# A change to a kernel

A Trainium2 kernel in raw Bass. Each change is traced through the code before it is run; then its result is given, and at the end why.

## The inputs

From the reference program:

~~~python
kernel_name = 'mk_gnn_resnorm_d2_gnn_r16_06e600'
~~~

The reference program's inputs, by name, type and shape:

~~~text
x: float32 [3125, 128]
src: int32 [100000]
dst: int32 [100000]
L0_gnn_W_self1: float32 [128, 128]
L0_gnn_W_neigh1: float32 [128, 128]
L0_gnn_b1: float32 [128]
L0_gnn_W_self2: float32 [128, 128]
L0_gnn_W_neigh2: float32 [128, 128]
L0_gnn_b2: float32 [128]
L1_gnn_W_pre0: float32 [256, 128]
L1_gnn_b_pre0: float32 [128]
L1_gnn_W_post0: float32 [1664, 128]
L1_gnn_b_post0: float32 [128]
L1_gnn_W_lin0: float32 [128, 128]
L1_gnn_b_lin0: float32 [128]
L1_gnn_ln_w0: float32 [128]
L1_gnn_ln_b0: float32 [128]
L1_gnn_W_pre1: float32 [256, 128]
L1_gnn_b_pre1: float32 [128]
L1_gnn_W_post1: float32 [1664, 128]
L1_gnn_b_post1: float32 [128]
L1_gnn_W_lin1: float32 [128, 128]
L1_gnn_b_lin1: float32 [128]
L1_gnn_ln_w1: float32 [128]
L1_gnn_ln_b1: float32 [128]
~~~

## The kernel

This version passes the check below. Parts that the changes do not touch are left out, as marked.

~~~python
import concourse.bass as bass
from concourse import mybir
from contextlib import ExitStack
F32 = mybir.dt.float32
I32 = mybir.dt.int32
BF16 = mybir.dt.bfloat16
F16 = mybir.dt.float16
ALU = mybir.AluOpType
ACT = mybir.ActivationFunctionType
AX = mybir.AxisListType
P = 128
F = 128
N = 3125
E = 100000
NB = 125
NT = N // NB
WIN = 7
# ... lines 18 to 20 left out
SAMPLE = 200
NS = E // SAMPLE
RUN_ROWS = [(0, 112), (112, P - 1)]
NEXT_ROWS = [(0, 112), (112, P - 2)]
NG = 5
GT = NT // NG
BATCHES = [range(0, NT // 2), range(NT // 2, NT)]
BIG = 3.0e38
# ... lines 29 to 46 stand in the diff
MAX_DEGREE = HALO
REST = 392
WINDOWS = REST // WIN
# ... lines 50 to 56 left out
GROUPS = [range(4 * g, min(4 * g + 4, NT)) for g in range(-(-NT // 4))]
PAIRS = (NT + 1) // 2
NSLOT = len(GROUPS) * PAIRS
SELECT_BANKS = [4, 6]
# ... lines 61 to 88 left out
SCANNED = [range(s * REST // NSLOT, (s + 1) * REST // NSLOT) for s in range(NSLOT)]
# ... lines 90 to 106 left out
OUT_LAG = 3
PRE = GT
SCAN0 = 4 * WIN
def gnn_kernel(nc, x, src, dst, w_self1, w_neigh1, b1, w_self2, w_neigh2, b2,
# ... lines 111 to 113 left out
    with ctx:
        def sb(name, shape, dt=F32):
            return ctx.enter_context(nc.sbuf_tensor(name, shape, dt))
        def sem(name):
            return ctx.enter_context(nc.semaphore(name))
# ... lines 119 to 130 left out
        X = sb("X", [P, NT, F])
        H = sb("H", [P, NT, F])
        C = sb("C", [P, NT, F])
        Y = sb("Y", [P, NT, F])
        MS = sb("MS", [P, 2, NT, F])
# ... lines 136 to 139 left out
        A = sb("A", [P, 2, NT, P], BF16)
        S = sb("S", [P, RING * 4 * PART * P], BF16)
        pick = S[:].rearrange("p (r b a d) -> p r b a d", r=RING, b=4, a=PART)
        picked = S[:, 0:2 * NT * P].rearrange("p (s q) -> p s q", s=2)
        scanned = sb("scanned", [P, 2 * WIN * 3 * F])
        rowsf = scanned[:]
        rows = rowsf[:, 0:2 * WIN * F].rearrange("p (w s f) -> p w s f", w=2, s=WIN)
        histf = rowsf[:, 2 * WIN * F:]
# ... lines 148 to 163 left out
        vectors = sb("vectors", [P, NV, F])
        ident = sb("ident", [P, P])
        ones = sb("ones", [P, P])
        lift = sb("lift", [P, F], BF16)
        limit = sb("limit", [P, 1])
        runm = sb("runm", [P, 3, P])
        cin = sb("cin", [P, 2, P + 1])
# ... lines 171 to 177 stand in the diff
        flagI = sb("flagI", [1, 1], I32)
        lhs = rowsf[:, 0:2 * GT * P].rearrange("p (a b) -> p a b", a=2)
        lhs_ext = rowsf[:, 0:3 * 2 * P].rearrange("p (a b) -> p a b", a=3)
        lhs_u = rowsf[:, 6 * P:9 * P].rearrange("p (a b) -> p a b", a=3)
        staged = rowsf[:, 9 * P:9 * P + 2 * GT * F].rearrange("p (s t f) -> p s t f", s=2, f=F)
        o = 9 * P + 2 * GT * F
        bn = rowsf[:, o:o + 2 * GT * 6].rearrange("p (t c) -> p t c", c=6)
# ... lines 185 to 205 stand in the diff
        o += P * PT // 2
        assert o <= 2 * WIN * F
        hf, cf, yf = (t[:].rearrange("p a b -> p (a b)") for t in (H, C, Y))
        msf = MS[:].rearrange("p m a f -> p (m a f)")
        stdf = STD.rearrange("p a f -> p (a f)")
        WIDE = HALO + STEPS
        dstI = hf.bitcast(I32)[:, 0:WIDE + 1]
        ints1 = hf.bitcast(I32)[:, WIDE + 8:2 * WIDE + 8]
        kposI = hf.bitcast(I32)[:, 2 * WIDE + 8:2 * WIDE + STEPS + 8]
        jsliceI = hf.bitcast(I32)[:, 2 * WIDE + STEPS + 8:2 * WIDE + STEPS + 8 + NT * PER_BLOCK]
        dstF = cf[:, 0:STEPS + 2]
        restart = cf[:, STEPS + 2:2 * STEPS + 2]
# ... lines 218 to 225 stand in the diff
        srcI = sf.bitcast(I32)[:, 0:WIDE]
        srcF = sf[:, WIDE:2 * WIDE]
        highF = sf[:, 2 * WIDE:3 * WIDE]
        keys = [sf[:, 3 * WIDE + i * WIDE // 2:3 * WIDE + (i + 1) * WIDE // 2].bitcast(F16) for i in range(2)]
        assert 4 * WIDE <= RING * 2 * PART * P
        same = [big[:, i * KEYS * STEPS // 2:(i + 1) * KEYS * STEPS // 2].bitcast(F16)
                .rearrange("p (m k) -> p m k", m=KEYS) for i in range(2)]
        sampI = msf.bitcast(I32)[0:1, 0:NS]
        sampF = msf[0:1, NS:2 * NS]
# ... lines 235 to 246 stand in the diff
        chunks = [ai[:, o:o + SAMPLE] for o in
                  [w * per_slot + P // 2 + i * SAMPLE for w in range(2) for i in range(in_a)]]
# ... lines 249 to 256 stand in the diff
        rstd = RSTD[:, 3 * GT:4 * GT]
        half_up, half_down, last_k, run_first = (tiny[:, i:i + 1] for i in (34, 35, 33, 32))
        at = [cf[:, i * STEPS:(i + 1) * STEPS] for i in range(4)] + \
            [yf[:, i * STEPS:(i + 1) * STEPS] for i in range(4)] + \
# ... lines 261 to 266 left out
        ps = ctx.enter_context(nc.psum_tensor("ps", [P, 8, 512], F32))
        acc = ps[:, 0:5]
        turn = ps[:, 5:7]
        turnf = turn.rearrange("p a b -> p (a b)")
        turn_u = ps[:, 7]
        consts = sem("consts")
# ... lines 273 to 280 left out
        dve_chain = sem("dve_chain")
        small_mm = sem("small_mm")
        pe_go = sem("pe_go")
        found = sem("found")
        wchunks_in = sem("wchunks_in")
        chunks_in = [sem("chunks_in0"), sem("chunks_in1")]
        aligned_in = [sem(f"aligned_in{j}") for j in range(COLS)]
        aligned_turned = sem("aligned_turned")
        windows_taken = sem("windows_taken")
# ... lines 290 to 293 left out
        act_ask = sem("act_ask")
        act_did = sem("act_did")
# ... lines 296 to 303 stand in the diff
        picks_made = sem("picks_made")
        counts_made = sem("counts_made")
        a_stored = [sem("a_stored0"), sem("a_stored1")]
        a_in = [sem("a_in0"), sem("a_in1")]
        parts_ready = sem("parts_ready")
# ... lines 309 to 363 left out
        zeroed = sem("zeroed")
# ... lines 365 to 401 left out
        def _(sp):
# ... lines 403 to 418 left out
            sp.dma_start(X[0:NB], x.rearrange("(b p) f -> p b f", p=NB)).then_inc(x_in, 16)
# ... lines 420 to 422 left out
            sp.dma_start(records[P * STEPS * REC:].rearrange("(p q) -> p q", p=P), recpad).then_inc(rec_out, 16)
            sp.dma_start(history[P * STEPS:P * STEPS + 1, :], fix[0:1, 0, :]).then_inc(zero_row, 16)
            sp.dma_start(rest_history[ZERO_ROW:ZERO_ROW + 1, :], fix[0:1, 0, :]).then_inc(zero_row, 16)
# ... lines 426 to 429 left out
            sp.dma_start(lift[NB + 1:NB + 2, :], fill_rows[1:2, 0:F]).then_inc(lift_in, 16)
# ... lines 431 to 443 left out
            def store_history(r):
                z = general
                sp.wait_ge(z.start, r + 1)
                with sp.Fori(0, NIT) as it:
                    for w in range(2):
                        sp.wait_ge(z.scan_ops, it * (4 * WIN) + (SCAN0 + 2 * WIN * (2 * NIT * r + w + 1)))
                        sp.dma_start(hist_general[:, bass.ds((it * 2 + w) * (WIN * 2 * F), WIN * 2 * F)],
                                     histf[:, w * WIN * 2 * F:(w + 1) * WIN * 2 * F]).then_inc(z.stored[w], 16)
# ... lines 452 to 478 left out
            def general_sums(g):
                with sp.If(flagged(sp)):
                    if g < 2:
                        sp.wait_ge(table_ready, g + 1)
                        sp.dma_start(by_block(tables[0]), (X, H)[g][:]).then_inc(table_in, 16)
# ... lines 484 to 498 left out
            for l in range(2):
# ... lines 500 to 515 left out
                if l == 1:
                    sp.wait_ge(xh_ready, 1)
                    sp.dma_start(x_plus_h, X[:].rearrange("p a f -> p (a f)")).then_inc(xh_out, 16)
# ... lines 519 to 523 left out
            for g in range(NG):
                sp.wait_ge(out_ready, g + 1)
                sp.dma_start(out[g * GT * NB:(g + 1) * GT * NB, :].rearrange("(b p) f -> p b f", p=NB),
                             Y[0:NB, g * GT:(g + 1) * GT, :]).then_inc(out_stored, 16)
            sp.wait_ge(out_stored, 16 * NG)
        @block.scalar
        def _(act):
# ... lines 531 to 553 left out
            def count_up_to(values, n, tiles):
                asked[0] += 1
                act.wait_ge(act_ask, asked[0])
# ... lines 557 to 564 left out
                act.sem_inc(act_did, 1)
# ... lines 566 to 571 left out
            act.sem_inc(counted, 2)
# ... lines 573 to 575 left out
            for w in range(2):
                act.dma_start(counts[0, :, 0:P], A[:, w, 0, :]).then_inc(a_stored[w], 16)
                act.wait_ge(a_stored[w], 16)
            def function(o, i, func):
                asked[0] += 1
                act.wait_ge(act_ask, asked[0])
                nc.scalar.activation(o, i, func).then_inc(act_did, 1)
# ... lines 583 to 591 left out
            def finish_part(b, slot, q):
                if q == 0:
                    act.wait_ge(picks_made, b + 1)
# ... lines 595 to 597 left out
                if q == 0:
                    act.dma_start(picks_v[:, bass.ds(b, 1), :].rearrange("p b q -> p (b q)"), picked[:, slot])\
                        .then_inc(a_stored[slot], 16)
                if q == NG - 1:
                    act.wait_ge(counts_made, b * NG + NG)
                    act.dma_start(counts_v[:, bass.ds(b, 1), :].rearrange("p b q -> p (b q)"), a)\
                        .then_inc(a_stored[slot], 16)
            def make_block(b, slot, first=False):
                act.wait_ge(summed, b + 1)
# ... lines 607 to 614 stand in the diff
                if not first:
                    take_sums(0, b - 1, 2 + 1 - slot, F)
            def load_block(b, slot):
                act.dma_start(A[:, slot].rearrange("p a d -> p (a d)"),
                              counts_v[:, bass.ds(b, 1), :].rearrange("p b q -> p (b q)")).then_inc(a_in[slot], 16)
            def sums(k, width):
                act.wait_ge(parts_ready, k + 1)
# ... lines 622 to 653 left out
            def operands_of(z, l, b):
# ... lines 655 to 659 left out
                nc.scalar.copy(operands[:, 3], tile((X, H)[l][:], b)).then_inc(z.means, 1)
# ... lines 661 to 697 left out
            def post(l):
                def copy_u(b, t):
                    act.wait_ge(lin_turned, b + (NT * l + 1))
                    act.wait_ge(lin_product, b + (NT * l - 1 + PRE))
                    nc.scalar.copy(lhs_u[:, SLOT[t % GT], :], turn_u[:, 0:P]).then_inc(lin_copied, 1)
# ... lines 703 to 732 left out
                if l == 1:
                    root(second_root(NG - 2))
# ... lines 735 to 744 stand in the diff
            for q in range(NG):
                finish_part(NT - 1, 0, q)
            take_sums(0, NT - 1, 2, F)
            for w in range(2):
                act.wait_ge(a_stored[w], 16 * (1 + 2 * ((NT + 1 - w) // 2)))
# ... lines 750 to 765 left out
        def _(pool):
            nc.gpsimd.memset(ident[:], 0.0).then_inc(pool_chain, 1)
            nc.gpsimd.memset(shift, 0.0).then_inc(pool_chain, 1)
# ... lines 769 to 779 stand in the diff
            pool.wait_ge(pool_chain, 4)
            nc.gpsimd.affine_select(out=ident[:], in_=ident[:], compare_op=ALU.not_equal, fill=1.0,
                                    base=0, pattern=[[-1, P]], channel_multiplier=1).then_inc(consts, 1)
            nc.gpsimd.affine_select(out=shift, in_=shift, compare_op=ALU.not_equal, fill=1.0,
                                    base=1, pattern=[[-1, P]], channel_multiplier=1).then_inc(consts, 1)
            nc.gpsimd.affine_select(out=wrap, in_=wrap, compare_op=ALU.not_equal, fill=1.0,
                                    base=-(NB - 1), pattern=[[P, P]], channel_multiplier=1)\
                .then_inc(consts, 1)
            nc.gpsimd.affine_select(out=limit[:], in_=limit[:], compare_op=ALU.not_equal, fill=200.0,
                                    base=-NB, pattern=[[0, 1]], channel_multiplier=1).then_inc(pool_chain, 1)
            pool.wait_ge(pool_chain, 5)
            nc.gpsimd.affine_select(out=limit[:], in_=limit[:], compare_op=ALU.not_equal, fill=200.0,
# ... lines 792 to 798 stand in the diff
            for i, tiles in enumerate(BATCHES):
                pool.wait_ge(found, 2 * i + 2)
# ... lines 801 to 805 left out
            windows = records.rearrange("(n c) -> n c", c=REC)
            pool.wait_ge(rec_ready, 2)
            pool.wait_ge(rec_out, 32)
            for j in range(COLS):
# ... lines 810 to 826 stand in the diff
                nc.gpsimd.indirect_dma_start(
                    out=fix[:, 0, :], out_offset=None, in_=table,
# ... lines 829 to 841 left out
            def gather_all(r, landed, table):
                z = general
                pool.wait_ge(z.start, r + 1)
                with pool.Fori(0, NIT) as it:
                    for w in range(2):
                        pool.wait_ge(z.staged, it * 2 + (2 * (NIT + 1) * r + w + 1))
                        pool.sem_inc(pool_opened, 1)
# ... lines 849 to 875 left out
            nc.gpsimd.iota(r_kI, pattern=[[1, STEPS]], base=0, channel_multiplier=0).then_inc(rest_consts, 1)
# ... lines 877 to 879 left out
            nc.gpsimd.affine_select(out=r_shift, in_=r_shift, compare_op=ALU.not_equal, fill=1.0,
                                    base=1, pattern=[[-1, P]], channel_multiplier=1).then_inc(rest_consts, 1)
            nc.gpsimd.affine_select(out=r_wrap, in_=r_wrap, compare_op=ALU.not_equal, fill=1.0,
                                    base=-(NB - 1), pattern=[[P, P]], channel_multiplier=1)\
# ... lines 884 to 895 left out
        def _(pe):
            pe.sem_inc(product, 1)
            pe.sem_inc(tallied, 2)
# ... lines 899 to 901 left out
            pe.wait_ge(consts, 10)
            pe.wait_ge(pe_go, 1)
            nc.tensor.matmul(acc[:, 0, 0:NS], ones[0:1, :], sampF, start=True, stop=True).then_inc(small_mm, 1)
            pe.wait_ge(pe_go, 2)
            nc.tensor.matmul(acc[:, 3, 0:P], tiny[:, 4:5].to_broadcast([P, P]), ident[:],
                             start=True, stop=True).then_inc(small_mm, 1)
            pe.wait_ge(pe_go, 3)
# ... lines 909 to 918 stand in the diff
                for a in range(a0, a1):
                    for c in range(3):
                        m = nc.tensor.matmul(acc[:, bank, 0:width], A[0:NB, slot, a, :], XS[0:NB, a, c, 0:width],
# ... lines 922 to 955 stand in the diff
            pe.wait_ge(counts_made, NT * NG)
            add_block(0, NT - 1, 2, 0, F, 0, NT)
            pe.wait_ge(weights_in, 16 * 24)
            def sums(k, width):
                pe.wait_ge(parts_ready, k + 1)
# ... lines 961 to 992 left out
            def select(l, s):
                n = l * NSLOT + s
                bank, blocks = SELECT_BANKS[n % 2], GROUPS[slot_group(s)]
# ... lines 996 to 1006 left out
            def lift_absent(l, s):
                n = l * NSLOT + s
                bank, blocks = SELECT_BANKS[n % 2], GROUPS[slot_group(s)]
# ... lines 1010 to 1016 left out
            def main_scan(l):
# ... lines 1018 to 1026 left out
                def unit(b, q):
                    if b == 0 and q == 0:
                        pe.wait_ge(parts_ready, k + 1)
# ... lines 1030 to 1095 left out
            def dense(k, d, sources, rhs, at, gate=None):
# ... lines 1097 to 1099 left out
                for g in range(NG):
                    for q in range(n):
# ... lines 1102 to 1111 left out
                        c0, c1, first, final = at[q]
# ... lines 1113 to 1139 left out
        def _(dve):
            v = nc.vector
            chain = [0]
            link_sem = [dve_chain]
            general_links = [0]
            def link(ins):
# ... lines 1146 to 1156 stand in the diff
                return vectors[:, i, :].unsqueeze(1).to_broadcast([P, n, F])
            link(v.memset(dstI, -1))
            link(v.memset(srcI, 0))
            dve.sem_inc(padded, 1)
            link(v.memset(X[96:P], 0.0))
# ... lines 1162 to 1165 left out
            dve.sem_inc(onehots, 1)
# ... lines 1167 to 1175 left out
            link(v.memset(operands[0:1, 1], BIG))
            link(v.memset(absent, 0.0))
            link(v.memset(lift[:], 0.0))
# ... lines 1179 to 1185 stand in the diff
            link(v.tensor_scalar(limits, limits, -ROUND, None, ALU.add))
            link(v.scalar_tensor_tensor(limits, limits, float(NB - SPAN), sliceI, ALU.mult, ALU.add))
            link(v.scalar_tensor_tensor(limits, wcnt, float(SLICE - 1), limits, ALU.mult, ALU.add))
            link(v.tensor_copy(NODE, nodeI))
            link(v.tensor_copy(iota_c, jcodeI))
            link(v.tensor_copy(iota_s, jcodeI[:, 0:P].unsqueeze(2).to_broadcast([P, P, PT])))
            link(v.tensor_copy(slice_base, jsliceI))
            dve.wait_ge(samples_in, 16)
            link(v.tensor_copy(sampF, sampI))
            dve.sem_inc(pe_go, 1)
            dve.wait_ge(small_mm, 1)
# ... lines 1197 to 1204 stand in the diff
            dve.sem_inc(found, 1)
            dve.wait_ge(src_in, 16 * 5)
            own = dstI[:, HALO:WIDE]
            link(v.tensor_copy(srcF, srcI))
            link(v.tensor_scalar(highF, srcF, 1.0 / NB, -0.5 + 0.5 / NB, ALU.mult, ALU.add))
# ... lines 1210 to 1215 left out
            def find_chunks(i):
                at = slice(BATCHES[i][0], BATCHES[i][-1] + 1)
                dve.wait_ge(act_did, i + 1)
                link(v.tensor_scalar(CHUNK[:, at], CNT[:, at], 0.5, NS / 2 - 1, ALU.mult, ALU.add))
                link(v.tensor_scalar(CHUNK[:, at], CHUNK[:, at], 0.0, None, ALU.max))
                link(v.tensor_copy(chunkI[:, at], CHUNK[:, at]))
# ... lines 1222 to 1236 stand in the diff
                far = back - back % 2 + 2 * (m - 1)
                start = k[:, HALO - far:HALO - far + 1]
                return bass.AP(start.tensor, start.offset, [list(start.ap[0]), [2, m], [1, STEPS]])
            own_key = keys[0][:, HALO:WIDE]
            batches = []
            for first in (2, 1):
# ... lines 1243 to 1254 left out
            while m > 1:
                half = m // 2
# ... lines 1257 to 1272 left out
            fresh, inner, whole, kfirst, base = (tiny[:, i:i + 1] for i in (24, 25, 4, 26, 27))
# ... lines 1274 to 1280 left out
            dve.sem_inc(pe_go, 1)
# ... lines 1282 to 1288 left out
            dve.wait_ge(small_mm, 2)
# ... lines 1290 to 1293 left out
            def parts(t, at, rest):
# ... lines 1295 to 1299 left out
                link(v.tensor_tensor(p2, rest, p1, ALU.subtract))
            parts(X[:], 0, C[:])
            dve.wait_ge(act_did, 4)
            link(v.tensor_scalar(CNT, CNT, 0.5, SAMPLE / 2, ALU.mult, ALU.add))
            link(v.scalar_tensor_tensor(LE, CHUNK, float(SAMPLE), CNT, ALU.mult, ALU.add))
            dve.sem_inc(pe_go, 1)
# ... lines 1306 to 1315 stand in the diff
            link(v.tensor_scalar(HAS, M0, 0.0, None, ALU.is_gt))
            link(v.tensor_scalar(CNT, LE, -1.0 - P * STEPS, None, ALU.add))
            link(v.tensor_tensor(CNT, CNT, HAS, ALU.mult))
            link(v.tensor_scalar(CNT, CNT, float(P * STEPS), None, ALU.add))
            link(v.tensor_copy(endI, CNT))
            link(v.tensor_scalar(CNT, LE, -1.0, 0.0, ALU.add, ALU.max))
            link(v.tensor_copy(lastI, CNT))
            link(v.tensor_scalar(DEGC, M0, 1.0, None, ALU.max))
# ... lines 1324 to 1378 stand in the diff
            link(v.reciprocal(ATT, LOGD))
            link(v.tensor_scalar(ATT, ATT, avg, None, ALU.mult))
# ... lines 1381 to 1387 left out
            def front(z, l, b):
                dve.wait_ge(z.means, b + (NT * l + 1))
                v.tensor_tensor(operands[:, 0], operands[:, 0], operands[:, 1], ALU.add)
                v.scalar_tensor_tensor(operands[:, 2], tile(STD, b), RDEG[:, bass.ds(b, 1)], operands[:, 2],
                                       ALU.mult, ALU.subtract).then_inc(z.varied, 1)
# ... lines 1393 to 1442 left out
            def scan(r, n, kind):
# ... lines 1444 to 1448 left out
                with dve.Fori(0, NIT) as it:
                    for w in range(2):
# ... lines 1451 to 1454 left out
                        for s in range(WIN):
                            done = it * (4 * WIN) + (SCAN0 + 4 * WIN * NIT * r + 2 * WIN * w + 2 * s - 1)
                            last = hist[:, w, s - 1, :] if s else hist[:, 1 - w, WIN - 1, :]
# ... lines 1458 to 1469 left out
            def general_sums(g):
# ... lines 1471 to 1473 left out
                with dve.If(flagged(dve)):
# ... lines 1475 to 1488 left out
                    for w in range(2):
                        dve.wait_ge(a_stored[w], 16 * (1 + 2 * ((NT + 1 - w) // 2)))
# ... lines 1491 to 1606 left out
            dve.sem_inc(parts_ready, 1)
# ... lines 1608 to 1629 left out
            def take_top(l, s):
# ... lines 1631 to 1633 left out
                bank = SELECT_BANKS[n % 2]
                dve.wait_ge(selected, n + 1)
                if i == 0:
                    v.tensor_copy(top[:, :, 0:cols], ps[:, bank:bank + 2, 0:cols]).then_inc(topped, 1)
# ... lines 1638 to 1645 left out
            def take_low(l, s):
# ... lines 1647 to 1649 left out
                bank = SELECT_BANKS[n % 2]
                dve.wait_ge(lifted, n + 1)
                if i == 0:
                    v.tensor_copy(low[:, :, 0:cols], ps[:, bank:bank + 2, 0:cols]).then_inc(lowered, 1)
# ... lines 1654 to 1672 left out
            def scan_row(l, i):
# ... lines 1674 to 1680 left out
                last = hist[:, w, s - 1, :] if s else hist[:, 1 - w, WIN - 1, :]
# ... lines 1682 to 1688 left out
                v.scalar_tensor_tensor(hist[:, w, s, F:2 * F], last[:, F:2 * F], col, rows[:, w, s, :],
                                       ALU.subtract, ALU.min).then_inc(main.scan_ops, 1)
            def main_scan(l):
# ... lines 1692 to 1701 left out
                for s in range(NSLOT):
                    take_top(l, s)
                    half = len(SCANNED[s]) // 2
# ... lines 1705 to 1711 left out
                    if s < NG:
                        square_parts(s)
                        if s == NG - 1:
                            dve.sem_inc(parts_ready, 1)
# ... lines 1716 to 1718 left out
            def post(l):
# ... lines 1720 to 1726 left out
                def tile_step(b, t, j, mark, need):
# ... lines 1728 to 1731 left out
                    if j is not None:
                        bank = (t - OUT_LAG) % GT
# ... lines 1734 to 1814 left out
            for l, inp in ((0, X), (1, H)):
                d = f"pre{l}"
                def split(g):
                    v.tensor_tensor(tiles(C[:], g), acc[:, :, 0:F], over_n(V_BPRE[l], GT), ALU.add)\
                        .then_inc(evac, 1)
                    v.tensor_copy(tiles(Y[:], g), acc[:, :, F:2 * F]).then_inc(evac, 1)
# ... lines 1821 to 1847 left out
~~~

## The check

Each version is built for the chip and then run in the instruction-level simulator with its race detector on. The run must end, and the outputs must be finite and agree with the reference within bounds. A version can fail by a data race, a semaphore race, a deadlock, NaN or inf, wrong values, a read of memory that it has not written, or a refusal by the build. The simulator fills memory that was never written with NaN and refuses most reads of bytes that still belong to an earlier tile. The race detector takes semaphore waits and drains, with what follows from them, as order. Queue order serves between TensorE's matmuls and transposes, except in the row-tile case below; on another engine it does not order a compute instruction's write after an earlier compute instruction's read, whatever the distance. It also counts as data races, when nothing orders them, two engines on one PSUM bank and 32-partition quadrant, reads included; two matmuls from different row tiles of one tiling mode into one bank and quadrant; and two Pool instructions in which different Q7 cores both read or both write the same 16 partitions, the cores being counted from each operand's start partition. A wait on an engine's compute instruction covers its earlier compute instructions. Most reads of SBUF or PSUM bytes last written under another tensor's name are refused, padding included.

## Change 1, to the kernel above

~~~diff
--- before.py
+++ after.py
@@ -29,18 +29,19 @@
 OUT_OF_RANGE = 1.0e6
 EPS = 1.0e-5
 assert NB * NT == N and STEPS % (2 * WIN) == 0 and P * STEPS >= E and E % SAMPLE == 0 and NG * GT == NT
-SLICE = 9
-PER_BLOCK = 14
-PIECES = PER_BLOCK // 2
+SLICE = 6
+PER_BLOCK = 21
+STEP = 3
+PIECES = PER_BLOCK // STEP
 SPAN = PER_BLOCK * SLICE
-WT = 3
+WT = 2
 CODES = NT * SLICE
-CODES_PAD = CODES + CODES % 2
 WINDOW = WT * P
 COLS = -(-NT * PER_BLOCK // P)
-TURN_BANKS = [[4, 5, 6], [4, 5, 6], [7, 2, 3]]
+TURN_BANKS = [([4, 5, 6], 0), ([4, 5, 6], 1), ([7, 2, 3], 0), ([7, 2, 3], 1), ([4, 5, 6], 0)]
 REC = 3
-assert NB <= SPAN <= P and PER_BLOCK % 2 == 0 and PIECES % 2 == 1 and PIECES == NG + 2 and 2 * CODES <= 512
+assert NB <= SPAN <= P and PER_BLOCK % STEP == 0 and PIECES % 2 == 1 and PIECES == NG + 2
+assert STEP * CODES <= 512 and CODES < 256 and CODES % 2 == 0 and len(TURN_BANKS) == COLS
 REC_PAD = WINDOW
 FLAG_FROM = 0.5
 HALO = 64
@@ -171,7 +172,7 @@
         fix = sb("fix", [P, 2, 2 * F])
         small = sb("small", [P, 16, NT])
         tiny = sb("tiny", [P, 48])
-        slices = sb("slices", [P, 9 * COLS])
+        slices = sb("slices", [P, 4 * COLS])
         stats = sb("stats", [P, 2, GT, 2])
         icol = sb("icol", [P, 5, NT], I32)
         fixI = sb("fixI", [P, 2], I32)
@@ -185,21 +186,23 @@
         squares = MS[:].rearrange("p m a f -> p (m a f)")[:, 0:2 * WIN * F]\
             .rearrange("p (w s f) -> p w s f", w=2, s=WIN)
         keep = A[:].rearrange("p s a d -> p (s a d)").bitcast(F32)[:, 0:STEPS]
-        PT = 2 * WT
+        PT = STEP * WT
         hot_s = histf[:, 0:PT * P].bitcast(BF16).rearrange("p (h c t) -> p h c t", h=2, t=PT)
         o = PT * P
-        hot_c = histf[:, o:o + PT * CODES_PAD].bitcast(BF16).rearrange("p (t c) -> p t c", c=CODES_PAD)
-        o = CHUNKS_TO = max(o + PT * CODES_PAD, 11 * SAMPLE)
-        iota_c = histf[:, o:o + CODES_PAD // 2].bitcast(F16)
-        o += CODES_PAD // 2
+        plain_s = histf[:, o:o + PT * P].bitcast(BF16).rearrange("p (h c t) -> p h c t", h=2, t=PT)
+        o += PT * P
+        hot_c = histf[:, o:o + PT * CODES].bitcast(BF16).rearrange("p (h t c) -> p h t c", h=2, c=CODES)
+        o = CHUNKS_TO = max(o + PT * CODES, 11 * SAMPLE)
+        iota_c = histf[:, o:o + CODES // 2].bitcast(BF16)
+        o += CODES // 2
         assert o <= 2 * WIN * 2 * F
         shift = rowsf[:, 0:P]
         wrap = rowsf[:, P:2 * P]
         o = 2 * P
-        jcodeI = rowsf.bitcast(I32)[:, o:o + CODES_PAD]
-        o += CODES_PAD
-        sliceI = rowsf.bitcast(I32)[:, o:o + 2 * COLS]
-        o += 2 * COLS
+        jcodeI = rowsf.bitcast(I32)[:, o:o + CODES]
+        o += CODES
+        sliceI = rowsf.bitcast(I32)[:, o:o + COLS]
+        o += COLS
         slice_base = rowsf[:, o:o + NT * PER_BLOCK]
         o += NT * PER_BLOCK
         iota_s = rowsf[:, o:o + P * PT // 2].bitcast(F16).rearrange("p (c t) -> p c t", t=PT)
@@ -218,8 +221,9 @@
         ends = cf[:, 2 * STEPS + 2:3 * STEPS + 2]
         kpos = cf[:, 3 * STEPS + 2:4 * STEPS + 2]
         n = NT * PER_BLOCK * WT
-        codes, heavy = (hf[:, i * n:(i + 1) * n].rearrange("p (s t) -> p s t", t=WT) for i in range(2))
-        lows = hf[:, 2 * n:2 * n + n // 2].bitcast(F16).rearrange("p (s t) -> p s t", t=WT)
+        codes = hf[:, 0:n].bitcast(BF16).rearrange("p (s t u) -> p s t u", t=WT, u=2)
+        lows = hf[:, n:n + n // 2].bitcast(F16).rearrange("p (s t) -> p s t", t=WT)
+        heavy = hf[:, n + n // 2:2 * n].bitcast(BF16).rearrange("p (s t) -> p s t", t=WT)
         sf = S[:].bitcast(F32)
         aligned = sf[:, 0:COLS * WINDOW * REC].rearrange("p (j q) -> p j q", j=COLS)
         assert COLS * WINDOW * REC <= RING * 2 * PART * P and n % 2 == 0
@@ -235,12 +239,15 @@
         samples = msf[:, 2 * NS:3 * NS]
         rec = msf[:, 3 * NS:3 * NS + REC * STEPS].rearrange("p (k c) -> p k c", c=REC)
         o = 3 * NS + REC * STEPS
-        wchunks = msf.bitcast(I32)[:, o:o + 2 * COLS * SAMPLE].rearrange("p (j k) -> p j k", k=SAMPLE)
-        assert o + 2 * COLS * SAMPLE <= 2 * NT * F
-        wjunk = yf[:, 0:COLS * NS].bitcast(F16).rearrange("p (j k) -> p j k", k=NS)
-        wjunk2 = yf[:, 0:2 * COLS * SAMPLE].rearrange("p (j k) -> p j k", k=SAMPLE)
-        recpad = yf[:, COLS * NS:COLS * NS + REC * WT]
-        assert COLS * NS + REC * WT <= NT * F - 2 * NS
+        wchunks = msf.bitcast(I32)[:, o:o + COLS * SAMPLE].rearrange("p (j k) -> p j k", k=SAMPLE)
+        assert o + COLS * SAMPLE <= 2 * NT * F
+        assert COLS * NS % 2 == 0 and NS // 2 >= SAMPLE
+        wjunk = yf[:, 0:COLS * NS // 2].bitcast(F16).rearrange("p (j k) -> p j k", k=NS)
+        wjunk2 = yf[:, 0:COLS * SAMPLE].rearrange("p (j k) -> p j k", k=SAMPLE)
+        recpad = yf[:, COLS * NS // 2:COLS * NS // 2 + REC * WT]
+        o = COLS * NS // 2 + REC * WT
+        full = yf[:, o:o + NT * PER_BLOCK]
+        assert o + NT * PER_BLOCK <= NT * F - 2 * NS
         signs_out = yf[:, NT * F - 2 * NS:].rearrange("p (h k) -> p h k", h=2)
         ai, per_slot = A[:].rearrange("p s a d -> p (s a d)").bitcast(I32), NT * P // 2
         in_a = (per_slot - P // 2) // SAMPLE
@@ -249,8 +256,8 @@
         chunks += [histf.bitcast(I32)[:, i * SAMPLE:(i + 1) * SAMPLE] for i in range(NT - 2 * in_a)]
         assert (NT - 2 * in_a) * SAMPLE <= CHUNKS_TO
         nodeI, chunkI, endI, lastI, restI = (icol[:, i, :] for i in range(5))
-        wchunkI = fix[:, 1, 0:2 * COLS].bitcast(I32)
-        wstartI = fix[:, 1, 2 * COLS:3 * COLS].bitcast(I32)
+        wchunkI = fix[:, 1, 0:COLS].bitcast(I32)
+        wstartI = fix[:, 1, COLS:2 * COLS].bitcast(I32)
         (NODE, CNT, CHUNK, LE, LT, HAS, DEGC, RDEG, LOGD, AMP, ATT, M0, M1, M2, LOG1, RSTD) = \
             [small[:, i, :] for i in range(16)]
         scales, shifts, negmean = (RSTD[:, i * GT:(i + 1) * GT] for i in range(3))
@@ -296,8 +303,8 @@
         table_ready = sem("table_ready")
         table_in = sem("table_in")
         table_done = sem("table_done")
+        marked = sem("marked")
         onehots = sem("onehots")
-        onehots_pool = sem("onehots_pool")
         pool_opened = sem("pool_opened")
         tallied = sem("tallied")
         counted = sem("counted")
@@ -607,8 +614,8 @@
                 act.wait_ge(a_stored[slot], (b - slot) * 16 + 16)
                 for j in range(PIECES):
                     act.wait_ge(tallied, b * PIECES + (j + 3))
-                    nc.scalar.activation(A[:, slot, :, j * 2 * SLICE:(j + 1) * 2 * SLICE],
-                                         acc[:, (slot + j) % 2, 0:2 * CODES].rearrange("p (d a) -> p a d", a=NT),
+                    nc.scalar.activation(A[:, slot, :, j * STEP * SLICE:(j + 1) * STEP * SLICE],
+                                         acc[:, (slot + j) % 2, 0:STEP * CODES].rearrange("p (d a) -> p a d", a=NT),
                                          ACT.Abs, bias=half_up, scale=1.0).then_inc(counted, 1)
                     if 0 < j <= NG and not first:
                         finish_part(b - 1, 1 - slot, j - 1)
@@ -735,10 +742,10 @@
                 normalise(NG - 1, 0, GT - 1)
                 if l == 1:
                     root(second_root(NG - 1) - 1)
+            make_block(0, 0, first=True)
             function(LOGD, DEGC, ACT.Ln)
             function(LOG1, M0, ACT.Ln)
             nc.scalar.activation(M2[:, GT:GT + 1], DEGC[:, 0:1], ACT.Sqrt)
-            make_block(0, 0, first=True)
             with act.Fori(0, NT // 2) as i:
                 make_block(i * 2 + 1, 1)
                 make_block(i * 2 + 2, 0)
@@ -769,11 +776,10 @@
             nc.gpsimd.memset(wrap, 0.0).then_inc(pool_chain, 1)
             nc.gpsimd.memset(limit[:], FIRST / 2 - 0.5).then_inc(pool_chain, 1)
             nc.gpsimd.memset(ones[:], 1.0).then_inc(consts, 1)
-            nc.gpsimd.iota(sliceI.rearrange("p (a t) -> p a t", a=2), pattern=[[1, 2], [P, COLS]],
-                           base=0, channel_multiplier=1).then_inc(consts, 1)
+            nc.gpsimd.iota(sliceI, pattern=[[P, COLS]], base=0, channel_multiplier=1).then_inc(consts, 1)
             nc.gpsimd.iota(nodeI, pattern=[[NB, NT]], base=0, channel_multiplier=1).then_inc(consts, 1)
             nc.gpsimd.iota(kposI, pattern=[[1, STEPS]], base=0, channel_multiplier=0).then_inc(consts, 1)
-            nc.gpsimd.iota(jcodeI, pattern=[[1, CODES_PAD]], base=0, channel_multiplier=0).then_inc(consts, 1)
+            nc.gpsimd.iota(jcodeI, pattern=[[1, CODES]], base=0, channel_multiplier=0).then_inc(consts, 1)
             nc.gpsimd.iota(jsliceI.rearrange("p (b j) -> p b j", j=PER_BLOCK),
                            pattern=[[NB * NT, NT], [CODES, PER_BLOCK]], base=0,
                            channel_multiplier=0).then_inc(consts, 1)
@@ -792,7 +798,7 @@
                                     base=-NB - 1, pattern=[[0, 1]], channel_multiplier=1).then_inc(consts, 1)
             by_chunk = dst.rearrange("(s k) -> s k", k=SAMPLE)
             pool.wait_ge(found, 1)
-            for t in range(2 * COLS):
+            for t in range(COLS):
                 nc.gpsimd.indirect_dma_start(
                     out=wchunks[:, t, :], out_offset=None, in_=by_chunk,
                     in_offset=bass.IndirectOffsetOnAxis(ap=wchunkI[:, t:t + 1], axis=0)).then_inc(wchunks_in, 16)
@@ -810,17 +816,6 @@
                 nc.gpsimd.indirect_dma_start(
                     out=aligned[:, j, :], out_offset=None, in_=windows,
                     in_offset=bass.IndirectOffsetOnAxis(ap=wstartI[:, j:j + 1], axis=0)).then_inc(aligned_in[j], 16)
-            pool.sem_inc(onehots_pool, 1)
-            for n in range(NT * PIECES):
-                s = 2 * n + 1
-                if n == 0:
-                    pool.wait_ge(windows_taken, 1)
-                if n == PIECES:
-                    pool.wait_ge(windows_taken, COLS)
-                pool.wait_ge(tallied, n + 1)
-                pool.sem_inc(pool_opened, 1)
-                nc.gpsimd.tensor_scalar(hot_c[:, n % 2 * PT + PT - 1, :], iota_c, codes[:, s, WT - 1:WT],
-                                        heavy[:, s, WT - 1:WT], ALU.is_equal, ALU.mult).then_inc(onehots_pool, 1)
             def finish_scan(z, g, stored, table, runs, first_end, node_ends):
                 for w in range(2):
                     pool.wait_ge(z.stored[w], stored)
@@ -909,10 +904,6 @@
             nc.tensor.matmul(acc[:, 1, 0:NT], shift, LE, start=True, stop=False)
             nc.tensor.matmul(acc[:, 1, 1:NT], wrap, LE[:, 0:NT - 1], start=False, stop=True)\
                 .then_inc(small_mm, 1)
-            pe.wait_ge(pe_go, 4)
-            nc.tensor.matmul(acc[:, 2, 0:1], ones[0:NB], tiny[0:NB, 0:1], start=True, stop=True)
-            nc.tensor.matmul(acc[:, 2, 1:2], ones[:], tiny[:, 1:2], start=True, stop=True)\
-                .then_inc(small_mm, 1)
             def add_block(k, b, bank, slot, width, a0, a1):
                 if a0 == 0:
                     pe.wait_ge(sums_out, b + (NT * k + 1))
@@ -922,34 +913,39 @@
                                              start=a == 0 and c == 0, stop=a == NT - 1 and c == 2)
                 if a1 == NT:
                     m.then_inc(summed, 1)
-            def turn_windows(i, banks):
+            def turn_windows(i):
+                banks, half = TURN_BANKS[i]
                 pe.wait_ge(aligned_in[i], 16)
                 for c in range(REC):
                     for t in range(WT):
-                        m = nc.tensor.transpose(ps[:, banks[c], t * P:(t + 1) * P],
+                        o = (half * WT + t) * P
+                        m = nc.tensor.transpose(ps[:, banks[c], o:o + P],
                                                 aligned[:, i].rearrange("p (n k) -> p k n", k=WT * REC)[:, t * REC + c],
                                                 ident[:])
                 m.then_inc(aligned_turned, 1)
             def make_block(b, slot, first=False):
                 for j in range(PIECES):
-                    pe.wait_ge(onehots, b * PIECES + (j + 2))
-                    pe.wait_ge(onehots_pool, b * PIECES + (j + 2))
+                    pe.wait_ge(onehots, b * (2 * PIECES) + (2 * j + 3))
                     pe.wait_ge(counted, b * PIECES + (j + 1))
                     h = (slot + j) % 2
                     for t in range(PT):
                         at = t // WT * CODES
                         m = nc.tensor.matmul(acc[:, h, at:at + CODES], hot_s[:, h, :, t],
-                                             hot_c[:, h * PT + t, 0:CODES],
+                                             hot_c[:, h, t],
                                              start=t % WT == 0, stop=t % WT == WT - 1)
                     m.then_inc(tallied, 1)
-                    if first and j in (2, 4):
-                        turn_windows(j // 2, TURN_BANKS[j // 2])
+                    if first and 0 < j < COLS:
+                        turn_windows(j)
                     if not first and j > 1:
                         pe.wait_ge(counts_made, b * NG + (j - 1 - NG))
                         add_block(0, b - 1, 3 - slot, 1 - slot, F, (j - 2) * GT, (j - 1) * GT)
-            turn_windows(0, TURN_BANKS[0])
+            turn_windows(0)
             pe.wait_ge(parts_ready, 1)
             make_block(0, 0, first=True)
+            pe.wait_ge(pe_go, 4)
+            nc.tensor.matmul(turn_u[:, 0:1], ones[0:NB], tiny[0:NB, 0:1], start=True, stop=True)
+            nc.tensor.matmul(turn_u[:, 1:2], ones[:], tiny[:, 1:2], start=True, stop=True)\
+                .then_inc(small_mm, 1)
             with pe.Fori(0, NT // 2) as i:
                 make_block(i * 2 + 1, 1)
                 make_block(i * 2 + 2, 0)
@@ -1146,11 +1142,6 @@
                 chain[0] += 1
                 ins.then_inc(link_sem[0], 1)
                 dve.wait_ge(link_sem[0], chain[0])
-            asks = [4]
-            def ask():
-                asks[0] += 1
-                dve.sem_inc(act_ask, 1)
-                dve.wait_ge(act_did, asks[0])
             def over_f(t):
                 return t.unsqueeze(2).to_broadcast([P, NT, F])
             def over_n(i, n=NT):
@@ -1179,7 +1170,7 @@
             link(v.memset(absent[:, 0:F], -ABSENT))
             link(v.memset(absent[:, 3 * F:4 * F], 2 * ABSENT))
             dve.wait_ge(consts, 10)
-            limits, wcnt, wchunk, wstart = (slices[:, i * 2 * COLS:(i + 1) * 2 * COLS] for i in (0, 1, 2, 3))
+            limits, wcnt, wchunk, wstart = (slices[:, i * COLS:(i + 1) * COLS] for i in range(4))
             link(v.tensor_copy(wcnt, sliceI))
             link(v.tensor_scalar(limits, wcnt, 1.0 / PER_BLOCK, -0.5 + 0.5 / PER_BLOCK, ALU.mult, ALU.add))
             link(v.tensor_scalar(limits, limits, ROUND, None, ALU.add))
@@ -1197,8 +1188,8 @@
             link(v.tensor_copy(samples, acc[:, 0, 0:NS]))
             link(v.tensor_scalar(LT, NODE, 0.5, None, ALU.add))
             dve.sem_inc(act_ask, 2)
-            link(v.tensor_tensor(wjunk, samples.unsqueeze(1).to_broadcast([P, 2 * COLS, NS]),
-                                 limits.unsqueeze(2).to_broadcast([P, 2 * COLS, NS]), ALU.is_lt))
+            link(v.tensor_tensor(wjunk, samples.unsqueeze(1).to_broadcast([P, COLS, NS]),
+                                 limits.unsqueeze(2).to_broadcast([P, COLS, NS]), ALU.is_lt))
             link(v.tensor_reduce(wcnt, wjunk, AX.X, ALU.add))
             link(v.tensor_scalar(wchunk, wcnt, -1.0, 0.0, ALU.add, ALU.max))
             link(v.tensor_copy(wchunkI, wchunk))
@@ -1222,15 +1213,12 @@
                 dve.sem_inc(found, 1)
                 dve.sem_inc(act_ask, 1)
             find_chunks(0)
-            dve.wait_ge(wchunks_in, 16 * 2 * COLS)
-            link(v.tensor_tensor(wjunk2, wchunks, limits.unsqueeze(2).to_broadcast([P, 2 * COLS, SAMPLE]), ALU.is_lt))
+            dve.wait_ge(wchunks_in, 16 * COLS)
+            link(v.tensor_tensor(wjunk2, wchunks, limits.unsqueeze(2).to_broadcast([P, COLS, SAMPLE]), ALU.is_lt))
             link(v.tensor_reduce(wcnt, wjunk2, AX.X, ALU.add))
             link(v.scalar_tensor_tensor(wstart, wchunk, float(SAMPLE), wcnt, ALU.mult, ALU.add))
-            link(v.tensor_copy(wstartI, wstart[:, 0:COLS]))
+            link(v.tensor_copy(wstartI, wstart))
             dve.sem_inc(found, 1)
-            link(v.tensor_tensor(wcnt[:, 0:COLS], wstart[:, COLS:2 * COLS], wstart[:, 0:COLS], ALU.subtract))
-            link(v.tensor_reduce(wcnt[:, 0:1], wcnt[:, 0:COLS], AX.X, ALU.max))
-            link(v.tensor_scalar(wcnt[:, 0:1], wcnt[:, 0:1], float(WINDOW), None, ALU.is_gt))
             find_chunks(1)
             def earlier(back, m):
                 k = keys[back % 2]
@@ -1306,10 +1294,59 @@
             dve.wait_ge(small_mm, 3)
             link(v.tensor_copy(LT, acc[:, 1, 0:NT]))
             link(v.tensor_tensor(M0, LE, LT, ALU.subtract))
+            link(v.memset(A[:, :, :, SPAN:P], 0.0))
+            link(v.memset(plain_s[:, :, NB:NB + 2, :], -1.0))
+            link(v.memset(plain_s[:, :, NB + 2:P, :], 0.0))
+            dve.sem_inc(parts_ready, 1)
+            def pick_first(b, slot):
+                dve.wait_ge(counted, b * PIECES + (PIECES + 2))
+                v.tensor_scalar(picked[:, slot], A[:, slot].rearrange("p a d -> p (a d)"), limit[:], None,
+                                ALU.is_lt).then_inc(picks_made, 1)
+            def take_windows(i):
+                banks, half = TURN_BANKS[i]
+                dve.wait_ge(aligned_turned, i + 1)
+                n = min(P, NT * PER_BLOCK - i * P)
+                o = half * WT * P
+                got = [ps[:, bank, o:o + WT * P].rearrange("p (t s) -> p t s", t=WT)[:, :, 0:n] for bank in banks]
+                link(v.tensor_tensor(codes[:, i * P:i * P + n].rearrange("p s t u -> p t s u"),
+                                     got[0].unsqueeze(3).to_broadcast([P, WT, n, 2]),
+                                     slice_base[:, i * P:i * P + n].unsqueeze(1).unsqueeze(3)
+                                     .to_broadcast([P, WT, n, 2]), ALU.subtract))
+                link(v.tensor_copy(lows[:, i * P:i * P + n].rearrange("p s t -> p t s"), got[1]))
+                link(v.tensor_copy(heavy[:, i * P:i * P + n].rearrange("p s t -> p t s"), got[2]))
+            def by_step(t, n):
+                return t[:, STEP * n:STEP * (n + 1)].rearrange("p j t -> p (j t)")
+            def make_step(b, slot, j):
+                n, h = b * PIECES + j, (slot + j) % 2
+                dve.wait_ge(tallied, n + 1)
+                v.tensor_tensor(plain_s[:, h, 0:NB], iota_s[:, 0:NB],
+                                by_step(lows, n).unsqueeze(1).to_broadcast([P, NB, PT]), ALU.is_equal)\
+                    .then_inc(marked, 1)
+                v.tensor_tensor(hot_c[:, h].rearrange("p t (c u) -> p t c u", u=2),
+                                iota_c.rearrange("p (c u) -> p c u", u=2).unsqueeze(1)
+                                .to_broadcast([P, PT, CODES // 2, 2]),
+                                codes[:, STEP * n:STEP * (n + 1)].rearrange("p j t u -> p (j t) u").unsqueeze(2)
+                                .to_broadcast([P, PT, CODES // 2, 2]), ALU.is_equal).then_inc(onehots, 1)
+                dve.wait_ge(marked, n + 1)
+                v.tensor_tensor(hot_s[:, h], plain_s[:, h],
+                                by_step(heavy, n).unsqueeze(1).to_broadcast([P, P, PT]), ALU.mult)\
+                    .then_inc(onehots, 1)
+            take_windows(0)
+            for j in range(PIECES):
+                make_step(0, 0, j)
+            for i in range(1, COLS):
+                take_windows(i)
             over = tiny[:, 1:2]
-            link(v.tensor_reduce(over, M0, AX.X, ALU.max))
-            link(v.tensor_scalar(over, over, float(MAX_DEGREE), None, ALU.is_gt))
-            link(v.tensor_tensor(over, over, wcnt[:, 0:1], ALU.add))
+            last = codes[:, :, WT - 1, 0]
+            link(v.tensor_scalar(full, last, 0.0, None, ALU.is_ge))
+            link(v.scalar_tensor_tensor(full, last, float(CODES), full, ALU.is_lt, ALU.mult))
+            link(v.tensor_reduce(over, full, AX.X, ALU.max))
+            link(v.tensor_scalar(tiny[:, 36:37], NODE[:, 0:1], P - 1.0, None, ALU.is_equal))
+            link(v.tensor_tensor(over, over, tiny[:, 36:37], ALU.mult))
+            degree = tiny[:, 36:37]
+            link(v.tensor_reduce(degree, M0, AX.X, ALU.max))
+            link(v.tensor_scalar(degree, degree, float(MAX_DEGREE), None, ALU.is_gt))
+            link(v.tensor_tensor(over, over, degree, ALU.add))
             link(v.tensor_reduce(tiny[:, 37:38], later, AX.X, ALU.add))
             link(v.tensor_scalar(tiny[:, 37:38], tiny[:, 37:38], REST - 2.5, None, ALU.is_gt))
             link(v.tensor_tensor(over, over, tiny[:, 37:38], ALU.add))
@@ -1324,55 +1361,22 @@
             link(v.reciprocal(RDEG, DEGC))
             link(v.tensor_tensor(RDEG, RDEG, HAS, ALU.mult))
             link(v.tensor_scalar(DEGC, DEGC, 1.0, None, ALU.add))
-            ask()
+            dve.sem_inc(act_ask, 1)
             link(v.tensor_scalar(M0, M0, 1.0, None, ALU.add))
-            ask()
+            dve.sem_inc(act_ask, 1)
+            dve.wait_ge(act_did, 6)
             link(v.tensor_reduce(tiny[:, 0:1], LOG1, AX.X, ALU.add))
             dve.sem_inc(pe_go, 1)
             dve.wait_ge(small_mm, 4)
             avg, ravg = tiny[:, 6:7], tiny[:, 7:8]
-            link(v.tensor_scalar(avg, acc[:, 2, 0:1], 1.0 / N, None, ALU.mult))
-            link(v.tensor_scalar(flagI[:], acc[0:1, 2, 1:2], FLAG_FROM, None, ALU.is_ge))
+            link(v.tensor_scalar(avg, turn_u[:, 0:1], 1.0 / N, None, ALU.mult))
+            link(v.tensor_scalar(flagI[:], turn_u[0:1, 1:2], FLAG_FROM, None, ALU.is_ge))
             dve.sem_inc(flag_ready, 1)
-            link(v.memset(A[:, :, :, SPAN:P], 0.0))
-            link(v.memset(hot_s[:, :, NB:NB + 2, :], -1.0))
-            link(v.memset(hot_s[:, :, NB + 2:P, :], 0.0))
-            dve.sem_inc(parts_ready, 1)
-            def pick_first(b, slot):
-                dve.wait_ge(counted, b * PIECES + (PIECES + 2))
-                v.tensor_scalar(picked[:, slot], A[:, slot].rearrange("p a d -> p (a d)"), limit[:], None,
-                                ALU.is_lt).then_inc(picks_made, 1)
-            def take_windows(i, banks):
-                dve.wait_ge(aligned_turned, i + 1)
-                n = min(P, NT * PER_BLOCK - i * P)
-                own = [t[:, i * P:i * P + n].rearrange("p s t -> p t s") for t in (codes, lows, heavy)]
-                got = [ps[:, bank, 0:WT * P].rearrange("p (t s) -> p t s", t=WT)[:, :, 0:n] for bank in banks]
-                link(v.tensor_tensor(own[0], got[0], slice_base[:, i * P:i * P + n].unsqueeze(1)
-                                     .to_broadcast([P, WT, n]), ALU.subtract))
-                link(v.tensor_copy(own[1], got[1]))
-                link(v.tensor_copy(own[2], got[2]))
-                dve.sem_inc(windows_taken, 1)
-            def make_block(b, slot, first=False):
-                s = b * PER_BLOCK
+            for b in range(1, NT):
                 for j in range(PIECES):
-                    dve.wait_ge(tallied, b * PIECES + (j + 1))
-                    h = (slot + j) % 2
-                    v.tensor_tensor(hot_s[:, h, 0:NB], iota_s[:, 0:NB],
-                                    lows[:, s + 2 * j:s + 2 * j + 2].rearrange("p j t -> p (j t)").unsqueeze(1)
-                                    .to_broadcast([P, NB, PT]), ALU.is_equal)
-                    for t in range(PT - 1):
-                        i, q = s + 2 * j + t // WT, t % WT
-                        m = v.tensor_scalar(hot_c[:, h * PT + t, :], iota_c, codes[:, i, q:q + 1],
-                                            heavy[:, i, q:q + 1], ALU.is_equal, ALU.mult)
-                    m.then_inc(onehots, 1)
-                    if j == 1 and not first:
-                        pick_first(b - 1, 1 - slot)
-            take_windows(0, TURN_BANKS[0])
-            make_block(0, 0, first=True)
-            for i in range(1, COLS):
-                take_windows(i, TURN_BANKS[i])
-            for b in range(1, NT):
-                make_block(b, b % 2)
+                    make_step(b, b % 2, j)
+                    if j == 1:
+                        pick_first(b - 1, 1 - b % 2)
             pick_first(NT - 1, 0)
             link(v.reciprocal(ravg, avg))
             link(v.tensor_scalar(AMP, LOGD, ravg, None, ALU.mult))
~~~

### Trace

1. The diff, hunk by hunk.
 - Constants: SLICE 6, PER_BLOCK 21, STEP 3, PIECES 7, SPAN 126, WT 2, CODES 150, WINDOW 256, COLS 5, PT 6. TURN_BANKS becomes five (banks, half) pairs.
 - `slices` becomes 4*COLS wide.
 - `plain_s` is new in `histf`; `hot_c`, `iota_c` (BF16), `jcodeI` and `sliceI` are re-laid.
 - `codes` becomes doubled BF16 and `heavy` BF16, in `hf`. `wchunks`, `wjunk` and `recpad` are re-laid in `msf` and `yf`, and `full` is new in `yf`. `wchunkI` is narrower and `wstartI` wider.
 - Semaphore `marked` is added and `onehots_pool` dropped.
 - ACT evacuates 450 columns, and `make_block(0, 0)` moves ahead of the Ln calls.
 - Pool has fewer chunk gathers and loses its one-hot loop.
 - PE: the average/flag matmuls move to `turn_u` after block 0, `turn_windows` uses halves, and the calls go at j = 1..4.
 - DVE: block 0 moves ahead of the flag arithmetic, and steps are built by `make_step`. `take_windows(1..4)` comes after block 0, and the `windows_taken` increment is gone.

2. Asserts. 125 <= 126 <= 128, 21 % 3 = 0, and 7 is odd and equals NG + 2. STEP*CODES = 450 <= 512, CODES is even, and ceil(525/128) = 5 = len(TURN_BANKS). All hold.

3. `histf`: `hot_s` takes 768 words, `plain_s` 768, and `hot_c` 6*150 = 900, which ends at 2436. CHUNKS_TO = max(2436, 2200) = 2436. `iota_c` adds 75, giving 2511 <= 3584. The chunks in `histf` end at or below 2436 and are read by ACT's counts. DVE passes `dve.wait_ge(act_did, 4)` before `link(v.memset(plain_s...` overwrites them. The layout closes on that wait.

4. `hf`: n = 525*2 = 1050 words. `codes` takes 0:1050, `lows` 1050:1575 and `heavy` 1575:2100, all within 3200. Codes 0..149 are exact in BF16, and larger values cannot round down to 149. The integer views they overlay were used earlier by DVE behind `link`.

5. Could the operand shapes be refused? The `hot_c` write is [P, 6, 75, 2], with both inputs broadcast to the same shape: three free dimensions. The `codes` write is [P, 2, n, 2] with one PSUM input (`got[0]`) and one SBUF input (`slice_base`). The Trainium skill's PSUM page allows one tensor input from PSUM, and this is one. No refusal shows.

6. Do PE and DVE lock in block 0? `tallied` starts at 2 by `pe.sem_inc(tallied, 2)`, and `onehots` at 1 by `dve.sem_inc(onehots, 1)`. Step 0 waits for tallied >= 1, then raises onehots to 3. PE at j = 0 waits for `2*0 + 3` = 3. Step 1 brings 5, and PE at j = 1 waits for 5. Step 2 waits for tallied >= 3, which is matmul group 0. Step 6 waits for 7 and brings onehots to 15, and PE at j = 6 waits for 15. In block 1, j = 0, PE waits for 14 + 3 = 17, given by step n = 7. ACT waits for tallied >= j + 3, so piece 0 follows group 0. No cycle appears. The first increments of `summed` and `counted` lie partly in left-out lines.

7. Is `plain_s` safe under reuse? Step n + 2 writes the half that step n's multiply read. It first waits for tallied >= n + 3, meaning matmul group n. That group waited for `onehots` 2n + 3, the multiply's own increment. The read is therefore ordered. `marked` n + 1 covers the read after write between the compare and the multiply.

8. The moved scalar matmuls write `turn_u` (bank 7) after pe_go 4. DVE gives that increment after every `take_windows`, so their bank 7 reads are over. DVE's later read follows small_mm 4. ACT reaches the Ln calls after block 0, which needs only PE and DVE block 0 progress. DVE then waits for act_did 6 with no ring.

9. The turning banks. Window 0 goes to banks 4, 5, 6, columns 0:256. Window 1 goes to banks 4, 5, 6, columns 256:512. Windows 2 and 3 use banks 7, 2, 3, halves 0 and 1. Window 4 uses banks 4, 5, 6, half 0 again. PE calls `if first and 0 < j < COLS: turn_windows(j)` after `m.then_inc(tallied, 1)`. The only wait inside is `pe.wait_ge(aligned_in[i], 16)`, which concerns the gather and not DVE.

10. Window 1 against DVE's read of window 0: `turn_windows(1)` follows PE's wait for onehots >= 5, so it follows step 1, which comes after the linked `take_windows(0)`. Ordered.

11. Windows 2 and 3 against DVE reads: DVE starts `take_windows(1)` after step 6, whose wait is tallied >= 7 = 2 + 5, that is groups j = 0..4. The transposes of windows 1, 2 and 3 are issued before group 4, and a wait on PE's group 4 covers them. Half 1 of banks 7, 2, 3 is therefore finished before `take_windows(2)` reads half 0.

12. Window 4: is it ordered with `take_windows(1)`? PE order is group 4 (tallied becomes 7), then six transposes into banks 4, 5, 6, then group 5. DVE at tallied 7 runs step 6, then `dve.wait_ge(aligned_turned, 2)`, already met by windows 0 and 1. It then reads banks 4, 5, 6, columns 256:512. Window 4's completion would be aligned_turned 5, which is waited for only in `take_windows(4)`. In the other direction, before `turn_windows(4)` PE has waited for onehots 11 (step 4) and counted 5 (ACT), neither of which includes DVE's `take_windows(1)`. Nothing orders the two.

13. Does the disjointness of the halves save it? The columns differ, but bank and partitions are the same. The Trainium skill's PSUM page states that a TensorE write and a VectorE read in one bank and quadrant collide even at disjoint columns, and that guarding must be by bank. The check counts it too. The bytes of window 1 are not overwritten, so the fault is the bank conflict. In the old layout window 1 had banks 4, 5, 6 and window 2 had 7, 2, 3, so no later window came back to a bank still unread.

14. Remaining places. `full` reads `last` over 525 slots. All are written, since window 4 covers the last 13. `picked` and `A` are used as before, with the `counted` waits kept. Removing Pool's loop removes the `windows_taken` waits, and no Pool reader of `codes` remains.

15. Forecast. The layouts, counts and step semaphores close. The fault is the missing edge between PE's window 4 transposes and DVE's read of window 1 in banks 4, 5 and 6. It is unordered on every schedule, so a detector that works from semaphore order should report a data race there in block 0, before any output exists.

Verdict before the run: it fails with a data race (chance of passing: 7 in 100).

### Result

The version failed with a data race.

~~~text
RaceCondition: Single-core race (core 0)
WRITE(A) without proper synchronization with prior op READ(A) that updates a_stored0 to 16, but this WRITE only waited on a_stored0 >= 0. The prior op is SDMA packets on HWDGE queue of Activation (qActDynamicHW) engines 0,1,2,3,4,5,6,7,8,9,10,11,12,13,14,15 (#29 on engine 0).
Prior Instruction I-896 : ACT DMACopy wait:S[zeroed]>=1 out=[dt.bfloat16@counts_set:[[3200, 128], [1, 128]]] in=[dt.bfloat16@A_set:[[6400, 128], [1, 128]]] queue=qActDynamicHW mode=Copy oob_is_err=True cce_op=AluOpType.bypass single_packet=False ant_dge_precooked=True  update:S[a_stored0]+=16
Current Instruction I-15516 : DVE Memset wait:S[dve_chain]>=100 out=[dt.uint32@A_set+63:[[3200, 128], [64, 50]]] mode=Const constant=0  update:S[dve_chain]++1
~~~

## Trying a fix

The message pairs ACT's `DMACopy` of `A[:, 0, 0, :]` (I-896, `a_stored0` to 16) with DVE's `Memset` (I-15516). Offset 63, step 64 and count 50 in uint32 are columns 126:128 of all 50 blocks: `A[:, :, :, SPAN:P]`. ACT waits for the copy before its Ln calls. DVE formerly waited in `ask()` for act_did 5 and 6 before this memset; the change moved the memset ahead, leaving only act_did 4, which precedes the copies. The repair needs both copies complete: w = 1 reads slot 1 likewise. Waiting at the memset keeps block 0 early; no later increment of `a_stored` can precede these waits. Separately, step 12 holds: `turn_windows(4)` needs `take_windows(1)` finished, so `windows_taken` returns, with a wait for 2.

~~~diff
--- before.py
+++ after.py
@@ -916,4 +916,6 @@
             def turn_windows(i):
                 banks, half = TURN_BANKS[i]
+                if i == COLS - 1:
+                    pe.wait_ge(windows_taken, 2)
                 pe.wait_ge(aligned_in[i], 16)
                 for c in range(REC):
@@ -1295,4 +1297,6 @@
             link(v.tensor_copy(LT, acc[:, 1, 0:NT]))
             link(v.tensor_tensor(M0, LE, LT, ALU.subtract))
+            for w in range(2):
+                dve.wait_ge(a_stored[w], 16)
             link(v.memset(A[:, :, :, SPAN:P], 0.0))
             link(v.memset(plain_s[:, :, NB:NB + 2, :], -1.0))
@@ -1315,4 +1319,5 @@
                 link(v.tensor_copy(lows[:, i * P:i * P + n].rearrange("p s t -> p t s"), got[1]))
                 link(v.tensor_copy(heavy[:, i * P:i * P + n].rearrange("p s t -> p t s"), got[2]))
+                dve.sem_inc(windows_taken, 1)
             def by_step(t, n):
                 return t[:, STEP * n:STEP * (n + 1)].rearrange("p j t -> p (j t)")
~~~

Both reads of `A` precede the memset by their own semaphores. PE waits for two window reads only after group 4 is issued; DVE reaches them after step 6, which needs just tallied 7, so no cycle forms. Increments 3 to 5 follow the counted ones on DVE. The risk is another ordering formerly supplied by `ask()`, or `later`, whose place is in left-out lines, being overwritten before its moved position relative to the steps. Chance of passing: 77 in 100.

The patched version passed the check.

The run bears out that the patched version passes, though it was not run on a chip. The two waits for `a_stored` cure the reported fault. The `windows_taken` hunk supplies the order that step 12 misses, but no run tested it alone. It holds window 4's transposes, and the matmul groups after them, until DVE has read window 1. Of the two window reads that the wait counts, DVE makes window 0's before step 0, where PE's waits for `onehots` already ordered it, and only window 1's after step 6. By the printed lines, the memset of `A` could instead stand right after `dve.wait_ge(act_did, 6)`, which follows both priming stores; that placing was not run.

## Why change 1 failed

The rule comes from the check: a write needs semaphore order after another engine's earlier read, and here the read is a DMA's. What protected the memset before the change was the handshake with ACT, whose increments in `function` come after both waits for the priming stores.

Steps 12 and 13 name a second fault, which no run reported. By the check, two engines may not be unordered on one PSUM bank and 32-partition quadrant, whichever columns they touch.

The order for the memset is missing on a chip too, but harm is unclear: the DMA looks like a priming store, and the `zeroed` wait suggests that it copies zeros over which the memset puts zeros. The lines that would settle this are left out.

The trace in hindsight. The outcome was reached by a wrong cause: step 12 named window 4's transposes against `take_windows(1)`, while the run stopped at the memset of `A`. Step 14 is false: "`picked` and `A` are used as before, with the `counted` waits kept". Step 3 tested `dve.wait_ge(act_did, 4)` only for `plain_s` and the chunks, and step 1 omitted the moved memset. The bank conflict of steps 12 and 13 recounts correctly but was not reported. The patched version does not have it, since PE waits for `windows_taken` 2 before window 4. Whether that fault alone fails was not run. Step 15 is wrong in its forecast that the report would come at window 4's transposes, and in taking their missing edge for the only fault. Step 6 leaned on partly left-out increments.

To carry over. When a write moves ahead of a handshake with another engine, list what that handshake had implied, here ACT's wait for a DMA that reads the same bytes, and find a remaining wait that covers it or add one.
